# A change to a kernel

A Trainium2 kernel in raw Bass. Each change is traced through the code before it is run; then its result is given, and at the end why.

## The inputs

From the reference program:

~~~python
kernel_name = 'mk_seq_preln_d1_jaxref_r8_34bab7'
~~~

The reference program's inputs, by name, type and shape:

~~~text
L0_attn_x: float32 [2, 2048, 128]
L0_attn_in_W: float32 [128, 128]
L0_attn_in_b: float32 [128]
L0_attn_log_dt: float32 [128]
L0_attn_C: float32 [128, 32, 2]
L0_attn_log_A_real: float32 [128, 32]
L0_attn_A_imag: float32 [128, 32]
L0_attn_D_skip: float32 [128]
L0_attn_glu_W: float32 [256, 128]
L0_attn_glu_b: float32 [256]
L0_attn_out_W: float32 [128, 128]
L0_attn_out_b: float32 [128]
L0_ffn_router_w: float32 [128, 14]
L0_ffn_rms_w: float32 [14, 128]
L0_ffn_w1: float32 [14, 128, 256]
L0_ffn_w2: float32 [14, 256, 128]
L0_ffn_rms_w_s: float32 [2, 128]
L0_ffn_w1_s: float32 [2, 128, 256]
L0_ffn_w2_s: float32 [2, 256, 128]
~~~

## The kernel

This version passes the check below. Parts that the changes do not touch are left out, as marked.

~~~python
from contextlib import ExitStack
import numpy as np
import concourse.bass as bass
from concourse import mybir
F32 = mybir.dt.float32
U32 = mybir.dt.uint32
ALU = mybir.AluOpType
ACT = mybir.ActivationFunctionType
AX = mybir.AxisListType
P = 128
LN_EPS = 1e-5
RMS_EPS = 1.1920929e-07
PI = float(np.pi)
MAGIC = 12582912.0
LOG2E = float(np.log2(np.e))
LN2_HI = 0.693359375
LN2_LO = float(np.log(2.0) - 0.693359375)
TWO_PI = 6.2831850
FACT = [1.0, 1.0, 2.0, 6.0, 24.0, 120.0, 720.0, 5040.0, 40320.0, 362880.0]
def build_kernel(nc, x, in_w, in_b, log_dt, c_par, log_a, a_imag, d_skip, glu_w, glu_b,
                 out_w, out_b, router_w, rms_w, w1, w2, rms_ws, w1s, w2s, out):
    B, L, D = x.shape
    N = a_imag.shape[1]
    NT = B * L // P
    NC = L // P
    NPAIR = D // 2
    NG, HG = 4, D // 4
    PG = HG // 2
    NX = D // 4
    E, ES, HID = w1.shape[0], w1s.shape[0], w1.shape[2]
    EA, HC = E + ES, HID // P
    TOKENS = B * L
    ROUTES = 2 * TOKENS
    STEP = 6
    NBLK = -(-(ROUTES // P + E - 1) // STEP) * STEP
    UNROLL = 2 * STEP
    LOOPS = (NBLK - STEP) // UNROLL
    LOADS = NBLK - STEP + UNROLL
    RB = TOKENS // P + 1
    NULL = E * RB
    NROW = (NULL + 1) * P
    ROW = D + 2
    NOWHERE = 1 << 20
    CH = NT // 4
    TILES = 4
    RSQRT_SEED = float(0x5F1FFFF9)
    SH_FIRST, SH_LOOP = 20, 2
    WOVEN = 8
    SP_PADS = E - 4
    IN_BANKS, OUT_BANKS = (2, 0, 6), (3, 4, 5)
    HALF = NC // 2
    assert SH_FIRST + SH_LOOP * LOOPS == NT
    assert (NBLK - STEP) % UNROLL == 0 and (B, L, D, N) == (2, 2048, 128, 32) and (E, ES, HID) == (14, 2, 256)
    ctx = ExitStack()
    with ctx:
        def sb(name, shape, dt=F32):
            return ctx.enter_context(nc.sbuf_tensor(name, shape, dt))
        def sem(name):
            return ctx.enter_context(nc.semaphore(name))
        bank = [ctx.enter_context(nc.psum_tensor(f"bank{i}", [P, 512], F32)) for i in range(8)]
        x_sb = sb("x_sb", [P, NT, D])
        xn = sb("xn", [P, NT, D])
        xnT = sb("xnT", [P, 2, 512])
        u = sb("u", [P, D, NT])
        v1 = sb("v1", [P, D, 2, N])
        v2 = sb("v2", [P, NPAIR, P])
        area = sb("area", [P, 13312])
# ... lines 68 to 89 left out
        hx = area[:, 0:NT * 2 * ROW].rearrange("p (i k c) -> p i k c", i=NT, k=2)
# ... lines 91 to 94 left out
        seen, upto, first = [u_flat[:, 448 + 128 * i:448 + 128 * i + (TILES + 1) * E].rearrange("p (e i) -> p e i", e=E)
                             for i in range(3)]
        best = u_flat[:, 896:896 + 8 * TILES].rearrange("p (i n) -> p i n", i=TILES)
        which = u_flat[:, 960:960 + 8 * TILES].bitcast(U32).rearrange("p (i n) -> p i n", i=TILES)
        x2T = u_flat[:, 2048:3072].rearrange("p (z m) -> p z m", z=2)
        w2h = u_flat[:, 3584:4096].rearrange("p (e d) -> p e d", e=ES * HC)
        ended = u_flat[:, 1024:1024 + E]
        cols = u_flat[:, 1056:1058]
        xs = area[:, NT * 2 * ROW:NT * 2 * ROW + UNROLL * ROW].rearrange("p (z c) -> p z c", z=UNROLL)
        xsT = xn_flat[:, 0:768].rearrange("p (z c) -> p z c", z=3)
        act_sb = xn_flat[:, 768:2304].rearrange("p (z c) -> p z c", z=3)
        yb = area[:, 11032:11032 + STEP * D].rearrange("p (z c) -> p z c", z=STEP)
        ysh = area[:, 11800:12824].rearrange("p (z e m) -> p z e m", z=2, e=ES * HC)
        half = [ysh[:, 0], ysh[:, 1], u_flat[:, 3072:3584].rearrange("p (e m) -> p e m", e=ES * HC)]
        wc = v2_flat[:, 5120:8192].rearrange("p (z w c) -> p z w c", z=STEP, w=2)
        yl = area[:, 0:8192].rearrange("p (i m) -> p i m", i=NT)
        ident = sb("ident", [P, P])
        exch = sb("exch", [P, P])
        srow = sb("srow", [P, 1])
        halfpi = sb("halfpi", [P, 1])
        zero = sb("zero", [P, 1])
        spare = sb("spare", [P, 1])
        inb_bc = sb("inb_bc", [P, D])
        outb_bc = sb("outb_bc", [P, D])
        glub = sb("glub", [P, 2])
# ... lines 120 to 164 left out
        iota_e, region = cbig_flat[:, 256:256 + E], cbig_flat[:, 272:272 + E]
# ... lines 166 to 169 left out
        ybi = sb("ybi", [P, STEP])
        less = sb("less", [P, TILES])
        e2 = sb("e2", [P, TILES])
        total = sb("total", [P, TILES])
        gsum = sb("gsum", [P, TILES])
        e14 = [sb(f"e14_{i}", [P, E]) for i in range(4)]
        pos = area[:, 12824:12888].bitcast(U32).rearrange("p (k i) -> p k i", k=2)
        etab = sb("etab", [P, NBLK + STEP], U32)
        btab = sb("btab", [P, LOADS], U32)
        ptab = sb("ptab", [P, E], U32)
        last_of = sb("last_of", [P, STEP])
        ltab = sb("ltab", [P, STEP], U32)
        xs_dram = nc.dram_tensor("xs_dram", [NROW, ROW], F32, kind="Internal")
        y_dram = nc.dram_tensor("y_dram", [ROUTES, D], F32, kind="Internal")
        ab_dram = nc.dram_tensor("ab_dram", [D, 2 * N], F32, kind="Internal")
        kp_dram = nc.dram_tensor("kp_dram", [NG * P, 256], F32, kind="Internal")
        par_in = sem("par_in")
        x_in = [sem(f"x_in{g}") for g in range(4)]
        w_in = sem("w_in")
        b_in = sem("b_in")
        const_ready = sem("const_ready")
# ... lines 191 to 259 left out
        ids_ready = sem("ids_ready")
# ... lines 261 to 283 left out
        so_ps = sem("so_ps")
        so_added = sem("so_added")
        rows_out = sem("rows_out")
        xs_in = [sem(f"xs_in{z}") for z in range(UNROLL)]
        pool_turn = sem("pool_turn")
        xt_ps = sem("xt_ps")
        xt_ready = sem("xt_ready")
        wc_ready = sem("wc_ready")
        hid_ps = sem("hid_ps")
        act_ready = sem("act_ready")
        yb_ps = sem("yb_ps")
        yb_ready = sem("yb_ready")
        yb_out = [sem(f"yb_out{z}") for z in range(STEP)]
        y_in = [sem(f"y_in{c}") for c in range(CH)]
        sum_ready = sem("sum_ready")
        out_done = sem("out_done")
        def in_bank(u_):
            if WOVEN <= u_ < SH_FIRST:
                return IN_BANKS[(u_ - WOVEN) % 3]
            return {WOVEN - 3: 2, WOVEN - 1: 3}.get(u_, 6)
        def out_bank(u_):
            return OUT_BANKS[(u_ - WOVEN) // 4] if u_ >= WOVEN else 5
        def out_at(u_):
            return P * ((u_ - WOVEN) % 4) if u_ >= WOVEN else P * max(u_ - (WOVEN - 3), 0)
        x_tok = x.rearrange("b (c p) d -> p (b c) d", p=P)
        y_tok = y_dram.ap().rearrange("(p i k) d -> p i (k d)", p=P, k=2)
        def table_product(engine, g, r):
            return engine.tensor_tensor(v1[:, g * HG:(g + 1) * HG, r], mag[:, g].rearrange("p (h n) -> p h n", h=HG),
                                        trig[g][:, r].rearrange("p (h n) -> p h n", h=HG), ALU.mult)
        def state_copy(k, r, lo, hi):
            m, e = k // 2, k % 2
            dst = s_bd[64 * e + 32 * r:64 * e + 32 * r + 32, m::2, e, :].rearrange("p x (b c) -> p x b c", b=B)
            src = st[32 * k:32 * k + 32, r].rearrange("p x (b c) -> p x b c", b=B)
            return dst[:, :, :, lo + 1:hi + 1], src[:, :, :, lo:hi]
        def y_tiles(i):
            return y_sb[:, :, 16 * i:16 * i + 16].rearrange("p c (x k) -> p c x k", k=4)
        block = ctx.enter_context(nc.Block())
        @block.sync
        def _(sp):
# ... lines 323 to 326 left out
            def load_x(g):
                sp.dma_start(x_sb[:, 8 * g:8 * g + 8, :], x_tok[:, 8 * g:8 * g + 8, :]).then_inc(x_in[g], 16)
            for g in range(4):
                load_x(g)
            sp.wait_ge(ab_ready, 1)
            sp.dma_start(ab_dram.ap(), ab[:].rearrange("p a n -> p (a n)")).then_inc(ab_out, 16)
            sp.wait_ge(ab_out, 16)
            for g in range(NG):
# ... lines 335 to 352 left out
            sp.wait_ge(xinit_ready, 1)
            sp.dma_start(xs_dram.ap()[NULL * P:NROW, :], xinit[:]).then_inc(pads_out, 16)
            sp.wait_ge(b_ps, NG)
            sp.wait_ge(v2_ps, 16)
# ... lines 357 to 362 left out
            for e in range(0, SP_PADS, 4):
                _, ends = nc.values_load_multi_w_load_instructions(
                    ptab[0:1, e:min(e + 4, SP_PADS)], engines=[mybir.EngineType.SP], min_val=0, max_val=(NULL - 1) * P)
                for r in ends:
                    sp.dma_start(xs_dram.ap()[bass.ds(r, P), :], xinit[:]).then_inc(pads_out, 16)
            sp.wait_ge(btab_ready, 1)
            sp.wait_ge(pads_out, 16 * (E + 1))
            xs_rows = xs_dram.ap().rearrange("(b p) c -> p b c", p=P)
            def load_rows(n, z0, routed=None):
                _, places = nc.values_load_multi_w_load_instructions(
                    btab[0:1, bass.ds(n, 4)], engines=[mybir.EngineType.SP], min_val=0, max_val=NULL)
                if routed is not None:
                    sp.wait_ge(rows_out, routed)
                for z, r in enumerate(places, z0):
                    sp.dma_start(xs[:, z, :], xs_rows[:, bass.ds(r, 1), :]
                                 .rearrange("p b c -> p (b c)")).then_inc(xs_in[z], 16)
            for z in range(0, UNROLL, 4):
                load_rows(z, z, 16 * 2 * NT if z == 0 else None)
            with sp.Fori(0, LOOPS) as it:
                for z in range(0, UNROLL, 4):
                    sp.wait_ge(yb_ready, it * UNROLL + (z + 4 + 2))
                    load_rows(it * UNROLL + (UNROLL + z), z)
            sp.wait_ge(ltab_ready, 1)
            _, written = nc.values_load_multi_w_load_instructions(
                ltab[0:1, 0:STEP], engines=[mybir.EngineType.SP], min_val=16 * (ROUTES // P // STEP), max_val=16 * (NBLK // STEP))
            for z, r in enumerate(written):
                sp.wait_ge(yb_out[z], r)
            for c in range(CH):
                rows = slice(4 * c, 4 * c + 4)
                sp.dma_start(yl[:, rows], y_tok[:, rows]).then_inc(y_in[c], 16)
            out_tok = out.rearrange("b (c p) d -> p (b c) d", p=P)
            for c in range(CH):
                rows = slice(4 * c, 4 * c + 4)
                sp.wait_ge(sum_ready, c + 1)
                sp.dma_start(out_tok[:, rows], x_sb[:, rows]).then_inc(out_done, 16)
            for z in range(UNROLL):
                sp.wait_ge(xs_in[z], 16 * (LOADS // UNROLL))
            for z in range(STEP):
                sp.wait_ge(yb_out[z], 16 * (NBLK // STEP))
            sp.wait_ge(out_done, 16 * CH)
        @block.gpsimd
        def _(pool):
            g_ = nc.gpsimd
            steps = [0]
            def link(ins):
                steps[0] += 1
                ins.then_inc(pool_step, 1)
                pool.wait_ge(pool_step, steps[0])
            link(g_.memset(ident[:], 0.0))
            link(g_.affine_select(out=ident[:], in_=ident[:], compare_op=ALU.not_equal, fill=1.0,
# ... lines 413 to 419 left out
            link(g_.memset(zero[:], 0.0))
            g_.memset(dskip[:], 0.0).then_inc(dskip_zero, 1)
            link(g_.memset(xinit[:], 0.0))
            g_.memset(xinit[:, D:D + 1].bitcast(U32), NOWHERE).then_inc(xinit_ready, 1)
            link(g_.memset(cbig[:], 0.0))
            g_.engine_nop().then_inc(const_ready, 1)
            tt, ts = g_.tensor_tensor, g_.tensor_scalar
            pool.wait_ge(ab_ready, 1)
            link(ts(ey[:], ab[:, 0, :], -24.0, 1.0 / 32, ALU.max, ALU.mult))
            link(ts(em[:], ey[:], 1.0 / FACT[9], None, ALU.mult))
# ... lines 430 to 432 left out
            for _ in range(5):
                link(ts(ey[:], em[:], 2.0, None, ALU.add))
                link(tt(em[:], em[:], ey[:], ALU.mult))
            pool.wait_ge(inv_ready, 1)
            pool.wait_ge(psin_ready, 1)
            tS, cb, lr, li, er, gr, gi, tmp = t
            ar, ai = e33[:, 1:N + 1], aim[:]
# ... lines 440 to 472 left out
            link(tt(q1[:, 1, :], mag128[:], sn[:, 1, :], ALU.mult))
            g_.engine_nop().then_inc(q_ready, 1)
            pool.wait_ge(u_ps, 8)
            g_.memset(ksb, 0.0).then_inc(ksb_zero, 1)
            pool.wait_ge(k_ps, NG)
            link(g_.memset(ones, 1.0))
            link(g_.affine_select(out=upper, in_=ones, compare_op=ALU.is_gt, fill=0.0,
                                  base=0, pattern=[[1, P]], channel_multiplier=-1))
            g_.iota(iota_e, pattern=[[1, E]], base=0, channel_multiplier=0, allow_small_or_imprecise_dtypes=True)
            g_.iota(region, pattern=[[RB * P, E]], base=0, channel_multiplier=0,
                    allow_small_or_imprecise_dtypes=True).then_inc(iota_ready, 1)
            pool.wait_ge(y_ps, 1)
            pool.wait_ge(b_in, 48)
            pool.wait_ge(x0_ready, 2)
            for g in range(4):
                rows = slice(8 * g, 8 * g + 8)
                g_.tensor_tensor(x_sb[:, rows], x_sb[:, rows], outb_bc[:].unsqueeze(1).broadcast_to([P, 8, D]),
                                 ALU.add).then_inc(r0_ready, 1)
            pool.wait_ge(yq_ps, 8)
            ids = hx[:, :, :, D:D + 1].bitcast(U32).rearrange("p i k o -> p i (k o)")
            g_.iota(ids, pattern=[[2, NT], [1, 2]], base=0, channel_multiplier=2 * NT).then_inc(ids_ready, 1)
            pool.wait_ge(t0_ps, NG)
            g_.iota(seen[:, :, 0], pattern=[[RB, E]], base=0, channel_multiplier=0, allow_small_or_imprecise_dtypes=True)
            link(g_.memset(first, 1.0))
            g_.memset(first[:, :, 0:1], 0.0).then_inc(iota_ready, 1)
            pool.wait_ge(ids_ready, 1)
            for c in range(CH):
                pool.wait_ge(hx_ready, c + 1)
                pool.wait_ge(pos_ready, c + 1)
                for i in range(TILES * c, TILES * c + TILES):
                    for k in range(2):
                        pool.indirect_dma_start(out=xs_dram.ap(), out_offset=bass.IndirectOffsetOnAxis(ap=pos[:, k, i:i + 1], axis=0),
                                                in_=hx[:, i, k, :], in_offset=None, bounds_check=NROW - 1,
                                                oob_is_err=False).then_inc(rows_out, 16)
            last_row = pool.to_reg(ROUTES - 1)
            def send_block(z):
                pool.indirect_dma_start(out=y_dram.ap(), out_offset=bass.IndirectOffsetOnAxis(ap=ybi[:, z:z + 1].bitcast(U32), axis=0),
                                        in_=yb[:, z, :], in_offset=None, bounds_check=last_row,
                                        oob_is_err=False).then_inc(yb_out[z], 16)
            for z in range(STEP):
                pool.wait_ge(yb_ready, z + 1 + 2)
                send_block(z)
            with pool.Fori(0, LOOPS) as it:
                for z in range(UNROLL):
                    pool.wait_ge(yb_ready, it * UNROLL + (STEP + z + 1 + 2))
                    g_.sem_inc(pool_turn, 1)
                    send_block(z % STEP)
        @block.vector
        def _(dve):
            v = nc.vector
            steps = [0]
            def link(ins):
                steps[0] += 1
                ins.then_inc(dve_step, 1)
                dve.wait_ge(dve_step, steps[0])
            v.memset(s_bd[:], 0.0).then_inc(sbd_zero, 1)
            dve.wait_ge(w_in, 48)
            link(v.tensor_reduce(out=wsum[:], in_=wnat[:, 0, :], axis=AX.X, op=ALU.add))
            link(v.tensor_scalar(wsum[:], wsum[:], 1.0 / D, None, ALU.mult))
            v.tensor_scalar(wnat[:, 0, :], wnat[:, 0, :], wsum[:, 0:1], None, ALU.subtract).then_inc(centred, 1)
            dve.wait_ge(par_in, 64)
            link(v.tensor_scalar(p33[:], p33[:], -87.0, 88.0, ALU.max, ALU.min))
# ... lines 535 to 551 left out
            link(v.tensor_tensor(fr[:], fr[:], frq[:], ALU.subtract))
            v.tensor_scalar(frq[:].bitcast(U32), fr[:].bitcast(U32), 0x7FFFFFFF, None, ALU.bitwise_and).then_inc(turns_ready, 1)
            v.tensor_tensor(den[:], e33[:, 1:N + 1], e33[:, 1:N + 1], ALU.mult)
            link(v.tensor_tensor(inv[:], aim[:], aim[:], ALU.mult))
            link(v.tensor_tensor(den[:], den[:], inv[:], ALU.add))
            v.reciprocal(inv[:], den[:]).then_inc(inv_ready, 1)
            def ln_stats(g):
                dve.wait_ge(x_in[g], 16)
                for i in range(8 * g, 8 * g + 8):
                    last = v.bn_stats(stats[:, i, :], x_sb[:, i, :])
                link(last)
# ... lines 563 to 583 left out
            def reversed_roots():
                dve.wait_ge(rev_ps, 1)
                link(v.tensor_copy(rstdr[:], bank[0][:, 0:NT]))
# ... lines 587 to 601 left out
            def evict_u(i):
                dve.wait_ge(u_ps, i + 1)
                for c in range(4):
                    last = v.scalar_tensor_tensor(out=u[:, :, 4 * i + c], in0=bank[2 + i % 6][:, P * c:P * c + P],
                                                  scalar=rstdr[:, 4 * i + c:4 * i + c + 1], in1=inb_bc[:],
                                                  op0=ALU.mult, op1=ALU.add)
                last.then_inc(u_ready, 1)
            def products(g):
                dve.wait_ge(mag_ready, g + 1)
                dve.wait_ge(trig_ready, g + 1)
                table_product(v, g, 0).then_inc(v1_dve, 1)
                table_product(v, g, 1).then_inc(v1_dve, 1)
# ... lines 614 to 639 left out
            def weigh_states(g):
                dve.wait_ge(b_ps, g + 1)
                x_ = slice(8 * g, 8 * g + 8)
                shape = [P, 2, 8, NT]
                own = bank[g][:].rearrange("p (r x c) -> p r x c", r=2, x=8)
                cross = rnd[:, 512 * (g % 2):512 * (g % 2) + 512].rearrange("p (r x c) -> p r x c", r=2, x=8)
                v.tensor_tensor(st[:, :, x_], lw[:, 1:3, x_].unsqueeze(3).broadcast_to(shape), own, ALU.mult)
                link(v.tensor_tensor(cross, lw[:, 5, x_].unsqueeze(1).unsqueeze(3).broadcast_to(shape), own[:, ::-1], ALU.mult))
                v.tensor_tensor(st[:, :, x_], st[:, :, x_], cross, ALU.add).then_inc(st_dve, 1)
# ... lines 649 to 677 left out
            def glu(c):
                dve.wait_ge(ga_ready, c + 1)
                dve.wait_ge(sg_ready, c + 1)
                if c >= 2:
                    dve.wait_ge(o_ps, c - 1)
                v.scalar_tensor_tensor(out=aT[:, c % 2], in0=sg[:, c % 2], scalar=1.0, in1=ga[:, c % 2],
                                       op0=ALU.add, op1=ALU.mult).then_inc(aT_ready, 1)
            def over_experts(a):
                return a.unsqueeze(2).broadcast_to([P, TILES, E])
            after, nb, cnb, wgt = [x_[:] for x_ in e14]
            def gate_shared(u_):
                dve.wait_ge(tanh_ready, u_ + 1)
                z = half[u_ % 3].rearrange("p e m -> p (e m)")
                v.scalar_tensor_tensor(out=z, in0=z, scalar=1.0, in1=bank[in_bank(u_)][:],
                                       op0=ALU.add, op1=ALU.mult).then_inc(gated, 1)
            def chunk_step(c, r, unit):
# ... lines 694 to 710 left out
                if routes:
                    if r:
                        dve.wait_ge(ex_ready, r)
                    v.tensor_tensor(less[:], best[:, :, 1], best[:, :, 0], ALU.subtract)
                    v.tensor_tensor(lgm, lg, over_experts(best[:, :, 0]), ALU.subtract).then_inc(lg_ready, 1)
                    for i in range(TILES):
                        v.max_index(which[:, i, :], best[:, i, :], lg[:, i, :])
                if norm:
                    for i in range(TILES * c, TILES * c + TILES):
                        v.bn_stats(stats[:, i, :], x_sb[:, i, :])
                if unit >= 0:
                    gate_shared(unit)
                v.drain()
                if routes:
                    chosen = which[:, :, 0:2].rearrange("p i k -> p k i").unsqueeze(3).broadcast_to([P, 2, TILES, E])
                    v.tensor_tensor(oh, iota_e.unsqueeze(1).unsqueeze(1).broadcast_to([P, 2, TILES, E]), chosen, ALU.is_equal)
                if norm:
                    for i in range(TILES * c, TILES * c + TILES):
                        v.bn_aggr(mv[:, i, :], stats[:, i, :])
                v.drain()
                if routes:
                    v.tensor_tensor(seen[:, :, 1:TILES + 1].rearrange("p e i -> p i e"), oh[:, 0], oh[:, 1], ALU.add)
                if norm:
                    v.tensor_scalar(vars2[:, c, 1], mv[:, k, 1], LN_EPS, None, ALU.add)
                    v.tensor_scalar(vars2[:, c, 0], mv[:, k, 1], 1.0 + RMS_EPS, RMS_EPS * LN_EPS, ALU.mult, ALU.add)
                v.drain()
                if routes:
                    v.tensor_tensor_scan(upto.rearrange("p e i -> p (e i)"), first.rearrange("p e i -> p (e i)"),
                                         seen.rearrange("p e i -> p (e i)"), 0.0, ALU.mult, ALU.add)
                if norm:
                    v.tensor_scalar(y0.bitcast(U32), src.bitcast(U32), -0.5, RSQRT_SEED, ALU.mult, ALU.add)
                v.drain()
                if routes:
                    v.tensor_copy(seen[:, :, 0], upto[:, :, TILES]).then_inc(m_ready, 1)
                if c == CH:
                    gate_shared(WOVEN - 2)
# ... lines 747 to 785 left out
                if routes:
                    v.tensor_tensor(hx[:, kr, 1, D + 1], hx[:, kr, 0, D + 1], e2[:], ALU.mult).then_inc(pos_ready, 1)
                if norm:
                    v.scalar_tensor_tensor(out=root, in0=root, scalar=1.875, in1=y0, op0=ALU.add, op1=ALU.mult)
# ... lines 790 to 792 left out
            def add_looped(u_):
                dve.wait_ge(so_ps, u_ + 1)
                row = x_sb[:, bass.ds(u_, 1), :].rearrange("p i d -> p (i d)")
                v.tensor_tensor(row, bank[7][:, P:P + D], row, ALU.add).then_inc(so_added, 1)
            def add_group(u_, n):
                dve.wait_ge(so_ps, u_ + n)
                v.tensor_tensor(x_sb[:, u_:u_ + n], bank[out_bank(u_)][:, out_at(u_):out_at(u_) + P * n]
                                .rearrange("p (i d) -> p i d", i=n), x_sb[:, u_:u_ + n], ALU.add).then_inc(so_added, n)
            dve.wait_ge(rwm_ps, 1)
            v.scalar_tensor_tensor(out=rw[:], in0=bank[1][:, 0:E], scalar=-1.0 / D, in1=rw[:],
# ... lines 803 to 823 left out
            v.drain()
            v.tensor_scalar(wgt[:, E - 1:E], nb[:, E - 1:E], 0.0, float(2 * NULL), ALU.mult, ALU.add)
            v.tensor_scalar(ended, cnb, srow[:, 0:1], None, ALU.is_le)
            v.drain()
            v.tensor_reduce(cols[:, 0:1], ended[:, 0:E - 1], AX.X, ALU.add)
            v.tensor_tensor(nb, ended, wgt, ALU.mult)
            v.drain()
            v.tensor_reduce(cols[:, 1:2], nb, AX.X, ALU.add)
            v.drain()
            v.tensor_tensor(cols[:, 1:2], cols[:, 1:2], srow[:], ALU.add).then_inc(cols_ready, 1)
            dve.wait_ge(rows_ps, 1)
            v.tensor_scalar(etab[0:1, :], bank[1][0:1, P:P + NBLK + STEP], float(HID), None, ALU.mult)
            v.tensor_scalar(btab[0:1, :], bank[1][0:1, 2 * P:2 * P + LOADS], float(NULL), None, ALU.min)
            v.tensor_scalar(last_of[0:1], iota_e[0:1, 0:STEP], cnb[0:1, E - 1:E], -1.0 / STEP, ALU.subtract, ALU.mult)
            v.drain()
            v.engine_nop().then_inc(btab_ready, 1)
            v.tensor_scalar(last_of[0:1], last_of[0:1], (STEP - 1) / STEP - 0.5 + 1.0 / (2 * STEP), MAGIC, ALU.add, ALU.add)
            v.drain()
            v.tensor_scalar(ltab[0:1], last_of[0:1], -MAGIC, 16.0, ALU.add, ALU.mult)
            v.drain()
            v.engine_nop().then_inc(ltab_ready, 1)
            dve.wait_ge(o_ps, CH)
            v.engine_nop().then_inc(yb_ready, 2)
            def fetch_weights(at, z):
                r = dve.value_load(etab[0:1, bass.ds(at, 1)], min_val=0, max_val=(E - 1) * HID)
                v.tensor_copy(wc[:, z % STEP], v1_flat.rearrange("p (w m) -> p w m", w=2)[:, :, bass.ds(r, HID)]).then_inc(wc_ready, 1)
            dve.wait_ge(w1_ready, CH)
# ... lines 851 to 861 left out
            def finish_pair(q, p):
                row, z = 2 * p % UNROLL, 2 * p % STEP
                dve.wait_ge(yb_ps, q + 4)
                v.tensor_copy(ybi[:, z:z + 2].bitcast(U32), xs[:, row:row + 2, D].bitcast(U32))
                v.tensor_tensor(yb[:, z:z + 2], bank[4 + p % 2][:, 0:2 * D].rearrange("p (j d) -> p j d", j=2),
                                xs[:, row:row + 2, D + 1:D + 2].broadcast_to([P, 2, D]), ALU.mult).then_inc(yb_ready, 2)
                for j in range(2):
                    fetch_weights(q * 2 + (STEP + j), z + j)
            for p in range(STEP // 2):
                finish_pair(p, p)
            with dve.Fori(0, LOOPS) as it:
                for p in range(UNROLL // 2):
                    for j in range(2):
                        dve.wait_ge(yb_out[(2 * p + j) % STEP], it * (16 * UNROLL // STEP) + 16 * (1 + (2 * p + j) // STEP))
                    finish_pair(it * (UNROLL // 2) + (STEP // 2 + p), STEP // 2 + p)
                    if p % 3 == 2:
                        add_looped(it * SH_LOOP + (SH_FIRST + p // 3))
            for c in range(CH):
                rows = slice(4 * c, 4 * c + 4)
                dve.wait_ge(y_in[c], 16)
                link(v.tensor_tensor(x_sb[:, rows], x_sb[:, rows], yl[:, rows, 0:D], ALU.add))
                v.tensor_tensor(x_sb[:, rows], x_sb[:, rows], yl[:, rows, D:2 * D], ALU.add).then_inc(sum_ready, 1)
        @block.scalar
        def _(act):
            a = nc.scalar
            steps = [0]
            def link(ins):
                steps[0] += 1
                ins.then_inc(act_step, 1)
                act.wait_ge(act_step, steps[0])
            act.dma_start(wnat[:, 0, :], in_w).then_inc(w_in, 16)
# ... lines 893 to 900 left out
            def evict_xnT(i):
                act.wait_ge(xnT_ps, i + 1)
                if i >= 2:
                    act.wait_ge(u_ps, i - 1)
                a.copy(xnT[:, i % 2, :], bank[i % 2][:]).then_inc(xnT_ready, 1)
# ... lines 906 to 909 left out
            def magnitude(g):
                act.wait_ge(abb_in[g], 16)
                a.activation(mag[:, g].rearrange("p (h n) -> p h n", h=HG), abb[g][:, :, 0:N], ACT.Exp,
                             scale=srow[:, 0:1]).then_inc(mag_ready, 1)
            def sines(g):
                act.wait_ge(arg_ready, g + 1)
                a.activation(trig[g][:, 1], trig[g][:, 1], ACT.Sin, scale=TWO_PI)
                a.activation(trig[g][:, 0], trig[g][:, 0], ACT.Sin, scale=-TWO_PI,
                             bias=halfpi[:]).then_inc(trig_ready, 1)
# ... lines 919 to 930 left out
            def evict_v2(g):
                for i in range(4 * g, 4 * g + 4):
                    act.wait_ge(v2_ps, i + 1)
                    a.copy(v2[:, 4 * i:4 * i + 4, :], bank[4 + i % 3][:]
                           .rearrange("p (q s) -> p q s", q=4)).then_inc(v2_act, 1)
            def evict_k(g):
                act.wait_ge(k_ps, g + 1)
                link(a.copy(ksb[:, g, 127:255], bank[7][:, 0:P]))
                a.activation(ksb[:, g, 127:128], bank[7][:, 0:1], ACT.Identity,
                             bias=dskip[:, g:g + 1]).then_inc(k_ready, 1)
                act.wait_ge(k_ready, g + 1)
                act.dma_start(kp_dram.ap()[g * P:(g + 1) * P, :], ksb[:, g, :]).then_inc(kp_out[g], 16)
            def add_norm(lo, hi):
                for i in range(lo, hi):
                    last = a.activation(x_sb[:, i, :], x_sb[:, i, :], ACT.Identity, bias=nmr[:, i:i + 1],
                                        scale=rs1p[:, i:i + 1])
                return last
# ... lines 948 to 951 left out
            a.copy(lw[:, 0:2, :], turned[:, :, 0])
            a.copy(lw[:, 3:6:2, :], turned[:, :, 1]).then_inc(lw_act, 1)
            a.copy(rmsT[:], bank[6][:, P:P + EA]).then_inc(rms_ready, 1)
            evict_v2(0)
# ... lines 956 to 970 left out
            def copy_states(ks, lo, hi):
                for k in ks:
                    for r in range(2):
                        dst, src = state_copy(k, r, lo, hi)
                        last = a.copy(dst, src)
                return last
# ... lines 977 to 985 left out
            def gelu(i):
                act.wait_ge(y_ps, i + 1)
                a.activation(yq[:, 512 * i:512 * i + 512], bank[i][:], ACT.Gelu).then_inc(yq_ready, 1)
# ... lines 989 to 996 left out
            def copy_yT(c):
                act.wait_ge(yT_ps, c + 1)
                if c >= 2:
                    act.wait_ge(ag_ps, c - 1)
                a.copy(yT[:, c % 2], bank[0][:]).then_inc(yT_ready, 1)
            def gate_glu(c):
                act.wait_ge(ag_ps, c + 1)
                if c >= 2:
                    act.wait_ge(aT_ready, c - 1)
                a.activation(ga[:, c % 2], bank[2][:], ACT.Identity, bias=glub[:, 0:1]).then_inc(ga_ready, 1)
                a.activation(sg[:, c % 2], bank[3][:], ACT.Tanh, bias=glubh[:], scale=0.5).then_inc(sg_ready, 1)
            def normalise(c):
                act.wait_ge(scale_ready, c + 1)
                k = slice(4 * c, 4 * c + 4)
                for i in range(4):
                    last = a.activation(hx[:, 4 * c + i, 0, 0:D], x_sb[:, 4 * c + i, :], ACT.Identity,
                                        bias=shift[:, c, i:i + 1], scale=roots[:, c, 0, i:i + 1])
                last.then_inc(h0_ready, 1)
                act.wait_ge(h0_ready, c + 1)
                a.copy(hx[:, k, 1, 0:D], hx[:, k, 0, 0:D]).then_inc(hx_ready, 1)
            def copy_h0T(c):
                act.wait_ge(hT_ps, c + 1)
                a.copy(h0T[:, 512 * c:512 * c + 512], bank[0][:]).then_inc(hT_ready, 1)
            def copy_x2T(c):
                act.wait_ge(x2T_ps, c + 1)
                if c >= 2:
                    act.wait_ge(r_ps, c - 1)
                a.copy(x2T[:, c % 2], bank[5][:]).then_inc(x2T_ready, 1)
            def tanh_shared(u_):
                act.wait_ge(sh_ps, u_ + 1)
                if u_ >= 3:
                    act.wait_ge(so_ps, u_ - 2)
                a.activation(half[u_ % 3].rearrange("p e m -> p (e m)"), bank[in_bank(u_)][:], ACT.Tanh,
                             scale=0.5).then_inc(tanh_ready, 1)
            def exp_logits(c):
                act.wait_ge(lg_ready, c + 1)
                if c:
                    act.wait_ge(pos_ready, c)
                a.activation(e2[:], less[:], ACT.Exp)
                a.activation(gt, lgm, ACT.Exp).then_inc(ex_ready, 1)
# ... lines 1037 to 1066 left out
            def silu_shared(u_, z):
                act.wait_ge(sh_ps, u_ + 1)
                a.activation(ysh[:, z % 2].rearrange("p e m -> p (e m)"), bank[6][:], ACT.Silu).then_inc(sh_ready, 1)
# ... lines 1070 to 1072 left out
            for u_ in range(WOVEN, SH_FIRST):
# ... lines 1074 to 1077 left out
                if e < E:
                    if e == SP_PADS:
                        act.wait_ge(ptab_ready, 1)
                    r = act.value_load(ptab[0:1, e:e + 1], min_val=0, max_val=(NULL - 1) * P)
                    act.dma_start(xs_dram.ap()[bass.ds(r, P), :], xinit[:]).then_inc(pads_out, 16)
            a.nop().then_inc(xt_ready, 2)
            a.nop().then_inc(act_ready, 2)
            def copy_xsT(q, p):
                act.wait_ge(xt_ps, q + 1)
                act.wait_ge(hid_ps, q + 1)
                a.copy(xsT[:, p % 3], bank[p % 2][:, 0:2 * P]).then_inc(xt_ready, 1)
            def silu(q, p):
                act.wait_ge(hid_ps, q + 4)
                act.wait_ge(yb_ps, q + 1)
                a.activation(act_sb[:, p % 3], bank[2 + p % 2][:], ACT.Silu).then_inc(act_ready, 1)
# ... lines 1093 to 1106 left out
        def _(pe):
# ... lines 1108 to 1114 left out
            def turn_x(i):
                if i % 2 == 0:
                    pe.wait_ge(x_in[i // 2], 16)
                if i >= 2:
                    pe.wait_ge(xnT_ready, i - 1)
                for c in range(4):
                    last = mm(bank[i % 2][:, P * c:P * c + P], x_sb[:, 4 * i + c, :], exch[:], start=True, stop=True)
                last.then_inc(xnT_ps, 1)
            def project_in(i):
                pe.wait_ge(xnT_ready, i + 1)
                if i == 0:
                    pe.wait_ge(wT_ready, 1)
                if i >= 6:
                    pe.wait_ge(u_ready, i - 5)
                for c in range(4):
                    last = mm(bank[2 + i % 6][:, P * c:P * c + P], xnT[:, i % 2, P * c:P * c + P], wT[:, 0, :],
                              start=True, stop=True)
                last.then_inc(u_ps, 1)
            def states(g):
                pe.wait_ge(v1_dve, 2 * g + 2)
                pe.wait_ge(u_ready, 8)
                for x_ in range(8):
                    for r in range(2):
                        for k in range(4):
                            h = HG * g + 4 * x_ + k
                            last = mm(bank[g][32 * k:32 * k + 32, 256 * r + 32 * x_:256 * r + 32 * x_ + 32],
                                      v1[:, h, r, :], u[:, h, :], start=True, stop=True)
                last.then_inc(b_ps, 1)
            def turn_tables(g):
                pe.wait_ge(v1_dve, 2 * g + 2)
                for i in range(4 * g, 4 * g + 4):
                    if i >= 3:
                        pe.wait_ge(v2_act, i - 2)
                    if i == 2:
                        pe.wait_ge(rms_ready, 1)
                    for q in range(4):
                        p = 4 * i + q
                        last = tr(bank[4 + i % 3][:, P * q:P * q + P], v1[:, 2 * p:2 * p + 2].rearrange("p h r n -> p (h r n)"), ident[:])
                    last.then_inc(v2_ps, 1)
            def impulse(g):
                if g == 0:
                    pe.wait_ge(cbig_ready, 1)
                else:
                    pe.wait_ge(k_ready, g)
                pe.wait_ge(v2_act, 4 * g + 4)
                for i in range(4):
                    for b in range(4):
                        p = PG * g + 4 * b + i
                        last = mm(bank[7][32 * b:32 * b + 8, 0:P], cbig[:, p, :], v2[:, p, :],
                                  start=(i == 0), stop=(i == 3), skip_group_check=True)
                last.then_inc(k_ps, 1)
            turn_x(0)
            for i in range(8):
                if i < 7:
                    turn_x(i + 1)
                if i == 6:
                    pe.wait_ge(xnT_ready, 7)
                    pe.wait_ge(scaled, 1)
                    mm(bank[0][:, 0:NT], exch[:], rstd[:], start=True, stop=True).then_inc(rev_ps, 1)
                project_in(i)
            pe.wait_ge(u_ready, 8)
# ... lines 1176 to 1205 left out
            def read_states(i):
                for p in range(8 * i, 8 * i + 8):
                    m, x_ = p % 2, p // 2
                    last = mm(bank[i][64 * m:64 * m + 64, P * (x_ % 4):P * (x_ % 4) + P],
                              s_bd[:, p].rearrange("p e c -> p (e c)"), v2[:, p, :],
                              start=False, stop=(x_ % 4 == 3), skip_group_check=True)
                last.then_inc(y_ps, 1)
            def turn_gelu(i):
                pe.wait_ge(yq_ready, i + 1)
                for q in range(4):
                    last = tr(bank[i][:, P * q:P * q + P], yq[:, 512 * i + P * q:512 * i + P * q + P], ident[:])
                last.then_inc(yq_ps, 1)
# ... lines 1218 to 1226 left out
            def turn_y(c):
                if c:
                    pe.wait_ge(yT_ready, c)
                if c >= 4:
                    pe.wait_ge(hT_ready, c - 3)
                for q in range(4):
                    last = tr(bank[0][:, P * q:P * q + P], y_sb[:, 4 * c + q, :], ident[:])
                last.then_inc(yT_ps, 1)
            def glu_products(c):
                pe.wait_ge(yT_ready, c + 1)
                if c:
                    pe.wait_ge(ga_ready, c)
                    pe.wait_ge(sg_ready, c)
                mm(bank[2][:], wT[:, 1, :], yT[:, c % 2], start=True, stop=True)
                mm(bank[3][:], wT[:, 2, :], yT[:, c % 2], start=True, stop=True).then_inc(ag_ps, 1)
            def project_out(c):
                pe.wait_ge(aT_ready, c + 1)
                if c:
                    pe.wait_ge(x2_ready, c)
                for q in range(4):
                    last = mm(bank[4][:, P * q:P * q + P], aT[:, c % 2, P * q:P * q + P], wT[:, 3, :], start=True, stop=True)
                last.then_inc(o_ps, 1)
            def turn_h0(c):
                pe.wait_ge(h0_ready, c + 1)
                pe.wait_ge(yT_ready, min(c + 4, CH))
                if c:
                    pe.wait_ge(hT_ready, c)
                for q in range(4):
                    last = tr(bank[0][:, P * q:P * q + P], hx[:, 4 * c + q, 0, 0:D], ident[:])
                last.then_inc(hT_ps, 1)
            def turn_x2(c):
                pe.wait_ge(x2_ready, c + 1)
                if c:
                    pe.wait_ge(x2T_ready, c)
                if c >= 4:
                    pe.wait_ge(so_added, c - 3)
                for q in range(4):
                    last = tr(bank[5][:, P * q:P * q + P], x_sb[:, 4 * c + q, :], ident[:])
                last.then_inc(x2T_ps, 1)
            def route(c):
                pe.wait_ge(x2T_ready, c + 1)
                pe.wait_ge(rwc_ready, 1)
                if c:
                    pe.wait_ge(lg_ready, c)
                for i in range(TILES):
                    last = mm(bank[1][:, E * i:E * i + E], x2T[:, c % 2, P * i:P * i + P], rw[:], start=True, stop=True)
                last.then_inc(r_ps, 1)
            def count_routes(c):
                pe.wait_ge(m_ready, c + 1)
                if c:
                    pe.wait_ge(pos_ready, c)
                here = bank[7][:, 0:TILES * E]
                mm(here, upper, seen[:, :, 1:TILES + 1].rearrange("p e i -> p i e"), start=True, stop=False)
                mm(here, ones, upto[:, :, 0:TILES].rearrange("p e i -> p i e"), start=False, stop=True).then_inc(rank_ps, 1)
            def shared_in(u_):
                if u_ < WOVEN - 3:
# ... lines 1283 to 1301 left out
            def shared_out(u_):
                if u_ < WOVEN:
                    pe.wait_ge(gated, u_ + 1)
                    pe.wait_ge(x2T_ready, min(u_ + 4, CH))
                    if u_ == WOVEN - 3:
                        pe.wait_ge(so_added, u_)
                else:
                    pe.wait_ge(sh_ready, u_ + 1)
# ... lines 1310 to 1313 left out
                elif u_ == WOVEN + 8:
                    pe.wait_ge(so_added, WOVEN)
                for e in range(ES * HC):
                    last = mm(bank[out_bank(u_)][:, out_at(u_):out_at(u_) + D], half[u_ % 3][:, e, :],
# ... lines 1318 to 1323 left out
            for i in range(CH + 1):
# ... lines 1325 to 1340 left out
                if i == CH:
                    mm(bank[1][:, 0:E], ones, upto[:, :, TILES], start=True, stop=True).then_inc(count_ps, 1)
                if 3 <= i < CH - 2 or i == CH:
                    shared_out(i - 3)
# ... lines 1345 to 1369 left out
            def shared_in_loop(u_):
                pe.wait_ge(sh_ready, u_)
                for e in range(ES * HC):
                    last = mm(bank[6][:, P * e:P * e + P], w1_sb[:, E + e // HC, P * (e % HC):P * (e % HC) + P],
                              h0T[:, bass.ds(u_ * P, P)], start=True, stop=True)
                last.then_inc(sh_ps, 1)
            def shared_out_loop(u_, z):
                pe.wait_ge(sh_ready, u_ + 1)
                for e in range(ES * HC):
                    last = mm(bank[7][:, P:P + D], ysh[:, z % 2, e, :],
                              w2_sb[:, E + e // HC, e % HC, :], start=(e == 0), stop=(e == ES * HC - 1))
                last.then_inc(so_ps, 1)
            pe.nop().then_inc(hid_ps, 3)
            pe.nop().then_inc(yb_ps, 3)
            pe.wait_ge(so_added, SH_FIRST)
            def turn_rows(q, loads, p):
                for j in range(2):
                    pe.wait_ge(xs_in[(2 * p + j) % UNROLL], loads)
                pe.wait_ge(xt_ready, q + 1)
                for j in range(2):
                    last = tr(bank[p % 2][:, P * j:P * j + P], xs[:, (2 * p + j) % UNROLL, 0:D], ident[:])
                last.then_inc(xt_ps, 1)
            def first_matrix(q, p):
                pe.wait_ge(xt_ready, q + 3)
                pe.wait_ge(wc_ready, q * 2 + 2)
                pe.wait_ge(act_ready, q + 1)
                for j in range(2):
                    for c in range(HC):
                        last = mm(bank[2 + p % 2][:, HID * j + P * c:HID * j + P * c + P],
                                  wc[:, (2 * p + j) % STEP, 1, P * c:P * c + P], xsT[:, p % 3, P * j:P * j + P],
                                  start=True, stop=True)
                last.then_inc(hid_ps, 1)
            def second_matrix(q, p, kept=None):
                pe.wait_ge(act_ready, q + 3)
                if kept is not None:
                    pe.wait_ge(yb_ready, kept)
                for j in range(2):
                    for c in range(HC):
                        last = mm(bank[4 + p % 2][:, D * j:D * j + D], act_sb[:, p % 3, HID * j + P * c:HID * j + P * c + P],
                                  wc[:, (2 * p + j) % STEP, 0, P * c:P * c + P], start=(c == 0), stop=(c == HC - 1))
                last.then_inc(yb_ps, 1)
# ... lines 1411 to 1417 left out
            with pe.Fori(0, LOOPS) as it:
                for p in range(UNROLL // 2):
# ... lines 1420 to 1425 left out
                    if p % 3 == 1:
                        pe.wait_ge(so_added, it * SH_LOOP + (SH_FIRST + p // 3))
                        shared_out_loop(it * SH_LOOP + (SH_FIRST + p // 3), p // 3)
_INS = ['L0_attn_x', 'L0_attn_in_W', 'L0_attn_in_b', 'L0_attn_log_dt', 'L0_attn_C', 'L0_attn_log_A_real',
        'L0_attn_A_imag', 'L0_attn_D_skip', 'L0_attn_glu_W', 'L0_attn_glu_b', 'L0_attn_out_W', 'L0_attn_out_b',
        'L0_ffn_router_w', 'L0_ffn_rms_w', 'L0_ffn_w1', 'L0_ffn_w2', 'L0_ffn_rms_w_s', 'L0_ffn_w1_s', 'L0_ffn_w2_s']
def kernel(**inputs):
# ... lines 1433 to 1436 left out
    for name in _INS:
        a = np.ascontiguousarray(inputs[name])
        arrays[f"in_{name}"] = a
        args.append(nc.dram_tensor(f"in_{name}", a.shape, mybir.dt.from_np(a.dtype), kind="ExternalInput").ap())
    out = nc.dram_tensor("out_x", (2, 2048, 128), F32, kind="ExternalOutput").ap()
# ... lines 1442 to 1445 left out
~~~

## The check

Each version is built for the chip and then run in the instruction-level simulator with its race detector on. The run must end, and the outputs must be finite and agree with the reference within bounds. A version can fail by a data race, a semaphore race, a deadlock, NaN or inf, wrong values, a read of memory that it has not written, or a refusal by the build. The simulator fills memory that was never written with NaN and refuses most reads of bytes that still belong to an earlier tile.

## Change 1, to the kernel above

~~~diff
--- before.py
+++ after.py
@@ -47,6 +47,7 @@
     SH_FIRST, SH_LOOP = 20, 2
     WOVEN = 8
     SP_PADS = E - 4
+    DVE_SUMS, POOL_SUMS = (0, 1, 3, 4, 6, 7), (2, 5)
     IN_BANKS, OUT_BANKS = (2, 0, 6), (3, 4, 5)
     HALF = NC // 2
     assert SH_FIRST + SH_LOOP * LOOPS == NT
@@ -107,7 +108,7 @@
         ysh = area[:, 11800:12824].rearrange("p (z e m) -> p z e m", z=2, e=ES * HC)
         half = [ysh[:, 0], ysh[:, 1], u_flat[:, 3072:3584].rearrange("p (e m) -> p e m", e=ES * HC)]
         wc = v2_flat[:, 5120:8192].rearrange("p (z w c) -> p z w c", z=STEP, w=2)
-        yl = area[:, 0:8192].rearrange("p (i m) -> p i m", i=NT)
+        yl = area[:, 0:8192].rearrange("p (k i d) -> p k i d", k=2, i=NT)
         ident = sb("ident", [P, P])
         exch = sb("exch", [P, P])
         srow = sb("srow", [P, 1])
@@ -177,8 +178,9 @@
         etab = sb("etab", [P, NBLK + STEP], U32)
         btab = sb("btab", [P, LOADS], U32)
         ptab = sb("ptab", [P, E], U32)
-        last_of = sb("last_of", [P, STEP])
-        ltab = sb("ltab", [P, STEP], U32)
+        last_of = area[:, 12888:12888 + 2 * STEP].rearrange("p (k z) -> p k z", k=2)
+        falls = area[:, 12904:12904 + TILES]
+        ltab = sb("ltab", [P, 2, STEP], U32)
         xs_dram = nc.dram_tensor("xs_dram", [NROW, ROW], F32, kind="Internal")
         y_dram = nc.dram_tensor("y_dram", [ROUTES, D], F32, kind="Internal")
         ab_dram = nc.dram_tensor("ab_dram", [D, 2 * N], F32, kind="Internal")
@@ -294,8 +296,10 @@
         yb_ps = sem("yb_ps")
         yb_ready = sem("yb_ready")
         yb_out = [sem(f"yb_out{z}") for z in range(STEP)]
-        y_in = [sem(f"y_in{c}") for c in range(CH)]
+        low_in = [sem(f"low_in{c}") for c in range(CH // 2)]
+        high_in = [sem(f"high_in{c}") for c in range(CH)]
         sum_ready = sem("sum_ready")
+        pool_sum = sem("pool_sum")
         out_done = sem("out_done")
         def in_bank(u_):
             if WOVEN <= u_ < SH_FIRST:
@@ -306,7 +310,7 @@
         def out_at(u_):
             return P * ((u_ - WOVEN) % 4) if u_ >= WOVEN else P * max(u_ - (WOVEN - 3), 0)
         x_tok = x.rearrange("b (c p) d -> p (b c) d", p=P)
-        y_tok = y_dram.ap().rearrange("(p i k) d -> p i (k d)", p=P, k=2)
+        y_tok = y_dram.ap().rearrange("(k p i) d -> p k i d", p=P, k=2)
         def table_product(engine, g, r):
             return engine.tensor_tensor(v1[:, g * HG:(g + 1) * HG, r], mag[:, g].rearrange("p (h n) -> p h n", h=HG),
                                         trig[g][:, r].rearrange("p (h n) -> p h n", h=HG), ALU.mult)
@@ -383,17 +387,26 @@
                     sp.wait_ge(yb_ready, it * UNROLL + (z + 4 + 2))
                     load_rows(it * UNROLL + (UNROLL + z), z)
             sp.wait_ge(ltab_ready, 1)
-            _, written = nc.values_load_multi_w_load_instructions(
-                ltab[0:1, 0:STEP], engines=[mybir.EngineType.SP], min_val=16 * (ROUTES // P // STEP), max_val=16 * (NBLK // STEP))
-            for z, r in enumerate(written):
-                sp.wait_ge(yb_out[z], r)
+            def wait_written(k, least):
+                _, written = nc.values_load_multi_w_load_instructions(
+                    ltab[0:1, k], engines=[mybir.EngineType.SP], min_val=16 * (least // STEP), max_val=16 * (NBLK // STEP))
+                for z, r in enumerate(written):
+                    sp.wait_ge(yb_out[z], r)
+            wait_written(0, TOKENS // P)
+            for c in range(CH // 2):
+                rows = slice(8 * c, 8 * c + 8)
+                sp.dma_start(yl[:, 0, rows], y_tok[:, 0, rows]).then_inc(low_in[c], 16)
+            wait_written(1, ROUTES // P)
             for c in range(CH):
                 rows = slice(4 * c, 4 * c + 4)
-                sp.dma_start(yl[:, rows], y_tok[:, rows]).then_inc(y_in[c], 16)
+                sp.dma_start(yl[:, 1, rows], y_tok[:, 1, rows]).then_inc(high_in[c], 16)
             out_tok = out.rearrange("b (c p) d -> p (b c) d", p=P)
-            for c in range(CH):
+            for c in (0, 2, 1, 3, 5, 4, 6, 7):
                 rows = slice(4 * c, 4 * c + 4)
-                sp.wait_ge(sum_ready, c + 1)
+                if c in POOL_SUMS:
+                    sp.wait_ge(pool_sum, POOL_SUMS.index(c) + 1)
+                else:
+                    sp.wait_ge(sum_ready, DVE_SUMS.index(c) + 1)
                 sp.dma_start(out_tok[:, rows], x_sb[:, rows]).then_inc(out_done, 16)
             for z in range(UNROLL):
                 sp.wait_ge(xs_in[z], 16 * (LOADS // UNROLL))
@@ -490,7 +503,7 @@
                                  ALU.add).then_inc(r0_ready, 1)
             pool.wait_ge(yq_ps, 8)
             ids = hx[:, :, :, D:D + 1].bitcast(U32).rearrange("p i k o -> p i (k o)")
-            g_.iota(ids, pattern=[[2, NT], [1, 2]], base=0, channel_multiplier=2 * NT).then_inc(ids_ready, 1)
+            g_.iota(ids, pattern=[[1, NT], [TOKENS, 2]], base=0, channel_multiplier=NT).then_inc(ids_ready, 1)
             pool.wait_ge(t0_ps, NG)
             g_.iota(seen[:, :, 0], pattern=[[RB, E]], base=0, channel_multiplier=0, allow_small_or_imprecise_dtypes=True)
             link(g_.memset(first, 1.0))
@@ -517,6 +530,16 @@
                     pool.wait_ge(yb_ready, it * UNROLL + (STEP + z + 1 + 2))
                     g_.sem_inc(pool_turn, 1)
                     send_block(z % STEP)
+            pool.wait_ge(so_added, NT)
+            for k in range(2):
+                for c in POOL_SUMS:
+                    rows = slice(4 * c, 4 * c + 4)
+                    if k == 0:
+                        pool.wait_ge(low_in[c // 2], 16)
+                        link(g_.tensor_tensor(x_sb[:, rows], x_sb[:, rows], yl[:, 0, rows], ALU.add))
+                    else:
+                        pool.wait_ge(high_in[c], 16)
+                        g_.tensor_tensor(x_sb[:, rows], x_sb[:, rows], yl[:, 1, rows], ALU.add).then_inc(pool_sum, 1)
         @block.vector
         def _(dve):
             v = nc.vector
@@ -724,12 +747,19 @@
                 if routes:
                     chosen = which[:, :, 0:2].rearrange("p i k -> p k i").unsqueeze(3).broadcast_to([P, 2, TILES, E])
                     v.tensor_tensor(oh, iota_e.unsqueeze(1).unsqueeze(1).broadcast_to([P, 2, TILES, E]), chosen, ALU.is_equal)
+                    v.tensor_tensor(falls, which[:, :, 0], which[:, :, 1], ALU.is_gt)
                 if norm:
                     for i in range(TILES * c, TILES * c + TILES):
                         v.bn_aggr(mv[:, i, :], stats[:, i, :])
                 v.drain()
                 if routes:
                     v.tensor_tensor(seen[:, :, 1:TILES + 1].rearrange("p e i -> p i e"), oh[:, 0], oh[:, 1], ALU.add)
+                    if r == 0:
+                        dve.wait_ge(ids_ready, 1)
+                    for j in range(2):
+                        slot_id = hx[:, kr, j, D:D + 1].bitcast(U32).rearrange("p i o -> p (i o)")
+                        v.scalar_tensor_tensor(out=slot_id, in0=falls, scalar=float(TOKENS * (1 - 2 * j)), in1=slot_id,
+                                               op0=ALU.mult, op1=ALU.add)
                 if norm:
                     v.tensor_scalar(vars2[:, c, 1], mv[:, k, 1], LN_EPS, None, ALU.add)
                     v.tensor_scalar(vars2[:, c, 0], mv[:, k, 1], 1.0 + RMS_EPS, RMS_EPS * LN_EPS, ALU.mult, ALU.add)
@@ -834,7 +864,9 @@
             dve.wait_ge(rows_ps, 1)
             v.tensor_scalar(etab[0:1, :], bank[1][0:1, P:P + NBLK + STEP], float(HID), None, ALU.mult)
             v.tensor_scalar(btab[0:1, :], bank[1][0:1, 2 * P:2 * P + LOADS], float(NULL), None, ALU.min)
-            v.tensor_scalar(last_of[0:1], iota_e[0:1, 0:STEP], cnb[0:1, E - 1:E], -1.0 / STEP, ALU.subtract, ALU.mult)
+            for k in range(2):
+                v.tensor_scalar(last_of[0:1, k], iota_e[0:1, 0:STEP], cnb[0:1, E - 2 + k:E - 1 + k], -1.0 / STEP,
+                                ALU.subtract, ALU.mult)
             v.drain()
             v.engine_nop().then_inc(btab_ready, 1)
             v.tensor_scalar(last_of[0:1], last_of[0:1], (STEP - 1) / STEP - 0.5 + 1.0 / (2 * STEP), MAGIC, ALU.add, ALU.add)
@@ -876,11 +908,12 @@
                     finish_pair(it * (UNROLL // 2) + (STEP // 2 + p), STEP // 2 + p)
                     if p % 3 == 2:
                         add_looped(it * SH_LOOP + (SH_FIRST + p // 3))
-            for c in range(CH):
+            for c in DVE_SUMS:
                 rows = slice(4 * c, 4 * c + 4)
-                dve.wait_ge(y_in[c], 16)
-                link(v.tensor_tensor(x_sb[:, rows], x_sb[:, rows], yl[:, rows, 0:D], ALU.add))
-                v.tensor_tensor(x_sb[:, rows], x_sb[:, rows], yl[:, rows, D:2 * D], ALU.add).then_inc(sum_ready, 1)
+                dve.wait_ge(low_in[c // 2], 16)
+                link(v.tensor_tensor(x_sb[:, rows], x_sb[:, rows], yl[:, 0, rows], ALU.add))
+                dve.wait_ge(high_in[c], 16)
+                v.tensor_tensor(x_sb[:, rows], x_sb[:, rows], yl[:, 1, rows], ALU.add).then_inc(sum_ready, 1)
         @block.scalar
         def _(act):
             a = nc.scalar
~~~

### Trace

1. The diff, hunk by hunk.
   - New constants DVE_SUMS and POOL_SUMS.
   - `yl` becomes [P, k, i, d] over the same `area[:, 0:8192]`.
   - `last_of` moves into `area[:, 12888:12900]`, `falls` is new at `area[:, 12904:12908]`, and `ltab` is [P,2,6].
   - `y_in` gives way to `low_in` (4), `high_in` (8) and `pool_sum`.
   - `y_tok` is laid out "(k p i) d".
   - SP waits in two stages, loads low halves then high halves, and stores in a new order.
   - The Pool `ids` iota gets a new pattern.
   - Pool gains sums for chunks 2 and 5 after its loop.
   - DVE `chunk_step` computes `falls` and adjusts the slot ids in `hx`.
   - DVE builds two rows of `last_of`.
   - The DVE tail covers six chunks.

2. Row numbering. The iota gives id = i + 4096·k + 32·p. `y_tok` splits 8192 rows as k·4096 + p·32 + i, which is the same number. For p=127, i=31, k=1 the id is 4064+31+4096 = 8191 = `ROUTES - 1`, so the bounds check still admits it. Steps 1, 4096 and multiplier 32 are smaller than the `region` iota's 4224. The numbering agrees.

3. Do the adjusted ids stay a permutation? `falls` = 1 where the first choice has the larger expert index. Slot 0 adds +4096·falls and slot 1 adds -4096·falls. With falls 1, slot 0 goes from t to t+4096 and slot 1 from t+4096 to t. No negative value and no duplicate arises. The Trainium skill's page on VectorE says the compute is fp32 internally with integers exact below 2^24, so 8191 survives the U32 conversion both ways. Low rows therefore always belong to the smaller expert index, which is at most 12.

4. Ordering of those ids. `which` is filled by `max_index`, then `v.drain()`, then `falls`; another drain follows before the `scalar_tensor_tensor` pair. The next chunk's `falls` write lies several drains later. The old ids come from the Pool iota, and `if r == 0: dve.wait_ge(ids_ready, 1)` covers that write for all chunks. Pool scatters after `pool.wait_ge(pos_ready, c + 1)`, whose increment sits on a DVE instruction behind further drains. ACT's `normalise` and its copy write only columns 0:D, so column D=128 is DVE's alone. Could the new wait deadlock? The iota needs `yq_ps` 8, produced by `turn_gelu`, ahead of the GLU and routing; it does not depend on routing. The wait is satisfiable.

5. Operands. `hx[:, kr, j, D:D+1]` is [P,4,1], merged to [P,4] with stride 260; the `ids` view already merges a trailing size-1 axis the same way. `in0` is F32, `in1` and output U32, all in SBUF from partition 0. `kr` is bound in omitted lines of `chunk_step`; it is printed later in the same `if routes` context, but its binding place is not visible.

6. Bytes of `falls` and `last_of`. `pos` ends at 12888, `ysh` at 12824, `yb` at 11800, `xs` at 8320+1560 = 9880. The new ranges 12888-12900 and 12904-12908 lie inside 13312 and touch no printed late view. The earlier or unlisted views of `area` (lines 68 to 94) are left out, so an unseen tenant cannot be excluded; no printed line shows one. SBUF total: `last_of` frees 24 bytes and `ltab` gains 24.

7. The two thresholds. For k=0 the scalar is `cnb[.., 12:13]`, for k=1 `cnb[.., 13:14]`, the former total. The rounding gives floor((n-z+5)/6). With n=32, z=5: floor(32/6)=5, equal to the minimum 32//6=5, value 80. With n=64, z=5: 10, matching 64//6. The top is n=77, z=0: floor(82/6)=13, value 208, the maximum. The in-place second operation and the `ltab` write run over [1,2,6] on both sides, separated by drains, and `ltab_ready` follows. Each load reads `ltab[0:1, k]`, six values, as before.

8. Does the low load race with later sends? Blocks at or beyond cnb[12] belong to expert 13 or are pads. Expert 13 is always the larger index, so its ids are at least 4096; pads carry NOWHERE and are dropped. The bytes are disjoint. Would a detector treating the scatter as covering all of `y_dram` object? The earlier version also left block 77 unwaited: n ≤ 77 gives slot 5 a wait of 192 against a final 208, and its loads of `y_dram` overlapped that send. A whole-tensor rule would have struck there, so disjoint rows decide. Each `yb_out[z]` has one DMA in flight, since DVE waits on it before refilling `yb`; the counts are unambiguous.

9. `yl` over `hx`. The low load writes area 0:4096 earlier than before. The scatter reads of `hx` finished, because SP took `rows_out` to 16·64 before its first row load. `xs`, at 8320 and above, is clear of 8192.

10. Pool sums. `pool.wait_ge(so_added, NT)` needs 32: 20 from the first groups (PE itself waits for 20) plus 2·6 looped, LOOPS=(78-6)/12=6. Chunk 5 is tiles 20-23, all looped adds, covered. Chunk 2 uses `low_in[1]` (tiles 8-15), chunk 5 `low_in[2]` (16-23). The k=0 adds are linked through `pool_step`, so the k=1 adds see finished data; each core also stays on its own partitions. `pool_sum` rises for 2 then 5, matching `POOL_SUMS.index`. The same pattern of unlinked increments from consecutive Pool adds is in `r0_ready`. Pool's last send waits for 60+6+11+3=80, equal to 2+78, so its loop ends and the sums are reached.

11. DVE tail and stores. Chunks 0,1,3,4,6,7 wait `low_in[c//2]`, link, wait `high_in[c]`, and raise `sum_ready` to 1..6. SP's store order 0,2,1,3,5,4,6,7 meets sums 1, pool 1, 2, 3, pool 2, 4, 5, 6. Eight stores reach 16·8. No chunk is shared between DVE and Pool. SP issues all loads before waiting for any sum, so no cycle forms.

12. Semaphores: 8 removed, 13 added, net 5; the total cannot be formed from the printed lines. All else traced closes. The riskiest access is the early low-half read of `y_dram` beside sends still in flight; `slot_id` adjusted by `falls` together with the `cnb[.., 12]` wait closes it. Residual doubt lies in the omitted tenants of `area` and the binding of `kr`. The forecast is a pass.

Verdict before the run: it passes the check (chance of passing: 83 in 100).

### Result

The version passed the check. It also gave the right result on a Trainium2 chip.

## Why change 1 passed

A near version was refused by the build:

~~~text
AssertionError: ran out of SBUF while allocating tensor turned (dt.float32[128, 4]); need 16B, have 16B (base=229328, top=229344)
  line 1474, in kernel: build_kernel(nc, *args, out)
  line 183, in build_kernel: turned = sb("turned", [P, TILES])
  line 58, in sb: return ctx.enter_context(nc.sbuf_tensor(name, shape, dt))
~~~

From that version to this one:

~~~diff
--- before.py
+++ after.py
@@ -179,7 +179,7 @@
         btab = sb("btab", [P, LOADS], U32)
         ptab = sb("ptab", [P, E], U32)
-        last_of = sb("last_of", [P, 2, STEP])
+        last_of = area[:, 12888:12888 + 2 * STEP].rearrange("p (k z) -> p k z", k=2)
+        falls = area[:, 12904:12904 + TILES]
         ltab = sb("ltab", [P, 2, STEP], U32)
-        turned = sb("turned", [P, TILES])
         xs_dram = nc.dram_tensor("xs_dram", [NROW, ROW], F32, kind="Internal")
         y_dram = nc.dram_tensor("y_dram", [ROUTES, D], F32, kind="Internal")
@@ -748,5 +748,5 @@
                     chosen = which[:, :, 0:2].rearrange("p i k -> p k i").unsqueeze(3).broadcast_to([P, 2, TILES, E])
                     v.tensor_tensor(oh, iota_e.unsqueeze(1).unsqueeze(1).broadcast_to([P, 2, TILES, E]), chosen, ALU.is_equal)
-                    v.tensor_tensor(turned[:], which[:, :, 0], which[:, :, 1], ALU.is_gt)
+                    v.tensor_tensor(falls, which[:, :, 0], which[:, :, 1], ALU.is_gt)
                 if norm:
                     for i in range(TILES * c, TILES * c + TILES):
@@ -757,7 +757,8 @@
                     if r == 0:
                         dve.wait_ge(ids_ready, 1)
-                    for k in range(2):
-                        v.scalar_tensor_tensor(out=hx[:, kr, k, D].bitcast(U32), in0=turned[:], scalar=float(TOKENS * (1 - 2 * k)),
-                                               in1=hx[:, kr, k, D].bitcast(U32), op0=ALU.mult, op1=ALU.add)
+                    for j in range(2):
+                        slot_id = hx[:, kr, j, D:D + 1].bitcast(U32).rearrange("p i o -> p (i o)")
+                        v.scalar_tensor_tensor(out=slot_id, in0=falls, scalar=float(TOKENS * (1 - 2 * j)), in1=slot_id,
+                                               op0=ALU.mult, op1=ALU.add)
                 if norm:
                     v.tensor_scalar(vars2[:, c, 1], mv[:, k, 1], LN_EPS, None, ALU.add)
~~~

SBUF space was the narrowest point. In the passing kernel before the change, `last_of` and `ltab` were each `[P, STEP]`, 24 bytes a partition. The change needs two rows of each, plus four floats for the order flag.

The near version allocated all of it: `last_of` 48 bytes, `ltab` 48 and `turned` 16, which is 64 bytes more. The builder stopped at `turned = sb("turned", [P, TILES])` with `need 16B, have 16B (base=229328, top=229344)`. The message gives equal figures and does not say why the allocation is refused.

This version takes `last_of = area[:, 12888:12888 + 2 * STEP]` and `falls = area[:, 12904:12904 + TILES]` from a buffer that already exists. The 24 bytes freed by `last_of` equal the 24 that `ltab` gains, so named allocations do not grow. The two views end at 12900 and 12908, inside 13312 and past `pos`, which ends at 12888.

The rewritten id update also replaces `for k in range(2)` by `j`. The old name would have rebound the `k` that `mv[:, k, 1]` reads just below; that was not run.

The early load stays right because `falls` puts the smaller expert index in the low half, and `wait_written(0, TOKENS // P)` waits for the blocks up to `cnb` column 12.

The trace in hindsight. Step 6 decided it: `last_of` leaves the named allocations with 24 bytes, `ltab` grows by 24, and both new views of `area` fall past `pos`. Steps 3, 7 and 8 closed the early load. Steps 5 and 6 left the binding of `kr` and unseen views of `area` open; the pass shows no failure from either under this check, and the chip run gave the right result. Step 8's doubt about a whole-tensor rule on `y_dram` is likewise settled for the detector: it did not object. Step 12 could not form the semaphore total, and the build accepted it.

To carry over. When a change adds or widens small SBUF tensors in a nearly full kernel, add the bytes of every new and removed allocation, and do not count on a fit with no bytes to spare: here `need 16B, have 16B` was refused. If a table moves into a shared buffer instead, check that its range overlaps none of the views that live at the same time.
